# A change to a kernel

A Trainium2 kernel in raw Bass. Each change is traced through the code before it is run; then its result is given, and at the end why.

## The inputs

From the reference program:

~~~python
kernel_name = 'mk_gnn_resnorm_d1_gnn_r32_6c48cc'
~~~

The reference program's inputs, by name, type and shape:

~~~text
x: float32 [3125, 128]
src: int32 [100000]
dst: int32 [100000]
L0_gnn_Wq: float32 [2, 128, 128]
L0_gnn_bq: float32 [2, 128]
L0_gnn_Wk: float32 [2, 128, 128]
L0_gnn_bk: float32 [2, 128]
L0_gnn_Wv: float32 [2, 128, 128]
L0_gnn_bv: float32 [2, 128]
L0_gnn_Wo: float32 [2, 128, 128]
L0_gnn_bo: float32 [2, 128]
L0_gnn_Wpos: float32 [2, 128, 128]
L0_gnn_bpos: float32 [2, 128]
L0_gnn_Wdeg: float32 [2, 1, 128]
L0_gnn_bdeg: float32 [2, 128]
L0_gnn_ln1_g: float32 [2, 128]
L0_gnn_ln1_b: float32 [2, 128]
L0_gnn_ln2_g: float32 [2, 128]
L0_gnn_ln2_b: float32 [2, 128]
L0_gnn_W1: float32 [2, 128, 512]
L0_gnn_b1: float32 [2, 512]
L0_gnn_W2: float32 [2, 512, 128]
L0_gnn_b2: float32 [2, 128]
~~~

## The kernel

This version passes the check below. Parts that the changes do not touch are left out, as marked.

~~~python
import math
import numpy as np
import concourse.bass as bass
from concourse import mybir
from contextlib import ExitStack
F32 = mybir.dt.float32
BF16 = mybir.dt.bfloat16
I32 = mybir.dt.int32
ALU = mybir.AluOpType
ACT = mybir.ActivationFunctionType
AX = mybir.AxisListType
N, E, D, H, L, FF = 3125, 100000, 128, 8, 2, 512
HD = D // H
P = 128
NT = -(-N // P)
NLAST = N - (NT - 1) * P
GC = 8
GE = GC * P
WHOLE = E // GE
SECOND = GE // 2
FIRST = E - WHOLE * GE - SECOND
# ... lines 22 to 29 stand in the diff
FC = FF // P
LO = 64
HI = -(-N // (2 * LO)) * 2
# ... lines 33 to 37 left out
HOTS = 3
# ... lines 39 to 47 left out
FIRST_SLOT, SLOT_END = 18, 42
NSLOT = SLOT_END - FIRST_SLOT
# ... lines 50 to 53 left out
SCALE = float(HD) ** 0.5
# ... lines 55 to 61 left out
assert 2 * SLOT_END % TURN == 0 and 2 * SLOT_END + 10 < NG and 2 * FIRST_SLOT % TURN_OF_DVE == 0 and 2 * SLOT_END % TURN_OF_DVE == 0 and 2 * PAD >= NSLOT and NT % UN == 0 and 0 < FIRST <= SECOND and HB % 2 == 0 and ER < EC and NG % SLOTS == 3
def gnn_program(nc, x_d, src_d, dst_d, W, out_d):
    ctx = ExitStack()
    with ctx:
        def sb(name, shape, dt=F32):
            return ctx.enter_context(nc.sbuf_tensor(name, shape, dt))
        def sem(name):
            return ctx.enter_context(nc.semaphore(name))
        def spread(ap, axis, n):
            new = ap.unsqueeze(axis)
            shape = list(new.shape)
            shape[axis] = n
            return new.broadcast_to(shape)
        def sems(name, n=L):
            return [sem(f"{name}{i}") for i in range(n)]
        x = sb("x", [P, NT, D])
        qkv = sb("qkv", [P, NT, 3 * D])
        q_parts = sb("q_parts", [P, NT, 3 * D], BF16)
# ... lines 80 to 86 stand in the diff
        dist = sb("dist", [P, GE], BF16)
        hotT = sb("hotT", [P, 2, GE], BF16)
        hot = sb("hot", [P, 2, GC, P])
        prod = sb("prod", [P, GE])
        dots = sb("dots", [P, GC * H])
        not_nan = sb("not_nan", [P, GC * H])
        clipped = sb("clipped", [P, GC * H])
        att = sb("att", [P, GC * H])
        msg = sb("msg", [P, 2, GC, MW])
# ... lines 96 to 100 left out
        lane_row = sb("lane_row", [P, P])
        neg_base = sb("neg_base", [P, NT])
        neg_node = sb("neg_node", [P, NT])
# ... lines 104 to 146 left out
        src_i, dst_i, src_f, dst_f, dst_back = row_buf(0, I32), row_buf(1, I32), row_buf(2), row_buf(6), row_buf(7)
# ... lines 148 to 157 left out
        def carve(at, *shape):
            names = " ".join(f"d{k}" for k in range(len(shape)))
            sizes = {f"d{k}": n for k, n in enumerate(shape)}
            return qf[:, at:at + math.prod(shape)].rearrange(f"p ({names}) -> p {names}", **sizes)
# ... lines 162 to 164 left out
        count_bufs = [kv_flat[:, 3 * GE + i * EC:3 * GE + (i + 1) * EC] for i in range(3)]
        lo_i, hi_i = (buf.bitcast(I32) for buf in count_bufs[0:2])
        src_lo = count_bufs[2].bitcast(BF16).rearrange("p (c two) -> p c two", two=2)
        src_hi = hotT[:, :, :].rearrange("p b e -> p (b e)")[:, 0:2 * EC].rearrange("p (c two) -> p c two", two=2)
        src_ci = prod[:, 0:EC].bitcast(I32)
        zT_all = acc[:, :, 0:D]
        self_dots, self_ok, self_clip, self_scores = (
            msg[:, 0, :, :].rearrange("p c n -> p (c n)")[:, k * NT * H:(k + 1) * NT * H] for k in range(4))
        hid_slot = sb("hid_slot", [P, FF])
        ag, agT, x2, x3, z1T, z2, z2T = ([one[:, :]] for one in one_of_each.values())
        z1 = [z[:, 0, :]]
        x2_of = [x2[0], x2_odd[:, :]]
        hid = [hid_slot[:, :]]
# ... lines 178 to 185 stand in the diff
        kv_first = ([ps[:, kv_banks[t // 2], t % 2 * 2 * D:(t % 2 + 1) * 2 * D] for t in range(EARLY_KV)] +
                    [ps[:, kv_banks[(t - EARLY_KV + 4) % 6], 0:2 * D] for t in range(EARLY_KV, NT)])
        def bank(b, n):
            return ps[:, b, 0:n]
        in_slot = {"agT": bank(5, P), "o": bank(5, P), "z1T": bank(5, P), "h": [ps[:, 6, c * P:(c + 1) * P] for c in range(FC)],
                   "y": bank(6, P), "z2T": bank(4, P), "qkv": bank(4, 3 * D)}
        in_tail = {"agT": bank(7, P), "o": bank(1, P), "z1T": bank(7, P), "h": [bank(2 + c, P) for c in range(FC)],
                   "y": bank(0, P), "z2T": bank(7, P), "kv": bank(3, 2 * D), "q": bank(6, D)}
# ... lines 194 to 199 stand in the diff
        consts = sem("consts")
        src_in = sem("src_in")
        edges_in = sem("edges_in")
# ... lines 203 to 206 left out
        chain = sem("chain")
        src_rows = sem("src_rows")
        rows_T = sem("rows_T")
# ... lines 210 to 216 stand in the diff
        pair_ps = sem("pair_ps")
        tab_ready = sem("tab_ready")
        sq_ready = sem("sq_ready")
        sq_sum = sem("sq_sum")
        deg_sd = sem("deg_sd")
        f_ps = sem("f_ps")
# ... lines 223 to 247 left out
        kv_in = [sems(f"kv_in{l}_", SLOTS) for l in range(L)]
        dist_done = sems("dist_done")
# ... lines 250 to 255 left out
        exp_done = sems("exp_done")
        msg_done = sems("msg_done")
# ... lines 258 to 290 left out
        numbers_read = sem("numbers_read")
        h_part = sems("h_part")
        hid_part = sems("hid_part")
# ... lines 294 to 300 stand in the diff
            read = {}
            def word(d):
                if d not in read:
                    w = eng.value_load(pair_tab[0:1, bass.ds(base + d + 2, 1)], min_val=0, max_val=MAXPAIRS * WORD + WORD - 1)
                    least = 0 if isinstance(base, int) and base + d < 0 else 1
                    read[d] = (eng.snap((w >> WORD_BITS).with_bounds(min_val=least, max_val=MAXPAIRS)),
                               eng.snap((w & (WORD - 1)).with_bounds(min_val=1, max_val=MAXPAIRS + TOFF)))
                return read[d]
# ... lines 309 to 311 left out
        def after(eng, semaphore, n):
            if not isinstance(n, int) or n > 0:
                eng.wait_ge(semaphore, n)
        def chunks_of(g):
            return -(-edges_of(g)[1] // P) if isinstance(g, int) else GC
# ... lines 317 to 322 stand in the diff
            return g // 2 - FIRST_SLOT
        def slot_tile(eng, j):
# ... lines 325 to 329 left out
        def settle(eng):
            eng.wait_ge(consts, NCONST)
# ... lines 332 to 342 left out
        def at(t):
            return bass.ds(t, 1)
# ... lines 345 to 347 left out
        def _(sp):
            sp.dma_start(src_ci[:, 0:ER], src_d[0:P * ER].rearrange("(p c) -> p c", c=ER)).then_inc(src_in, 16)
            sp.wait_ge(pad_clear, 1)
            sp.dma_start(src_ci[0:EREST, ER:ER + 1], src_d[P * ER:E].rearrange("(p c) -> p c", c=1)).then_inc(src_in, 16)
            for rows, d in ((src_i, src_d), (dst_i, dst_d)):
                sp.dma_start(rows[3:NG, :], d[FIRST + SECOND + GE:E].rearrange("(g e) -> g e", e=GE)).then_inc(edges_in, 16)
            sp.wait_ge(rows_clear, 2)
            for rows, d in ((src_i, src_d), (dst_i, dst_d)):
                sp.dma_start(rows[2:3, :], d[FIRST + SECOND:FIRST + SECOND + GE].rearrange("(g e) -> g e", g=1)).then_inc(edges_in, 16)
                sp.dma_start(rows[1:2, 0:SECOND], d[FIRST:FIRST + SECOND].rearrange("(g e) -> g e", g=1)).then_inc(edges_in, 16)
                sp.dma_start(rows[0:1, 0:FIRST], d[0:FIRST].rearrange("(g e) -> g e", g=1)).then_inc(edges_in, 16)
            for l in range(L):
                after(sp, f_done, l)
                def load(to, what, done=raw_in):
                    sp.dma_start(to, what).then_inc(done[l], 16)
# ... lines 363 to 372 left out
            for l in range(L):
                load(wo[:, l, :], W["Wo"][l], kept_in)
# ... lines 375 to 380 stand in the diff
                sp.dma_start(table[:, a:b, :], qkv[:, a:b, D:3 * D]).then_inc(tab_out, 16)
            sp.wait_ge(tab_ready, 1)
            for l in range(L):
                def store(t, s):
                    if l < L - 1:
                        to = kv_tab[l + 1][t * P:(t + 1) * P, :] if isinstance(t, int) else kv_tab[l + 1][bass.ds(t * P, P), :]
                        sp.dma_start(to, qkv[:, at(t), D:3 * D].rearrange("p o d -> p (o d)")).then_inc(row_out[l], 16)
                    else:
                        to = out_d[t * P:(t + 1) * P, :] if isinstance(t, int) else out_tab[bass.ds(t * P, P), :]
                        sp.dma_start(to, z2[s]).then_inc(row_out[l], 16)
                def stored(n):
                    if not isinstance(n, int) or n > 0:
                        wait_for_number(sp, row_out[l], 16 * n)
                def ready(n):
                    wait_for_number(sp, next_done if l < L - 1 else z2_done[l], n)
# ... lines 396 to 406 stand in the diff
                        ready(n + 1)
                        stored(n)
                        store(slot_tile(sp, n), 0)
                start = tail_start(sp)
                with sp.If(start < NT - TAIL):
                    with sp.Fori(start, NT - TAIL) as done:
                        n = early_number(sp, done)
                        ready(n + 1)
                        stored(n)
                        store(early_tile(sp, done), 0)
                n = tail_number(sp)
                stored(n)
                if l == L - 1:
                    sp.dma_start(out_d[P:N, :], out_tab[P:N, :]).then_inc(tab_out, 16)
                ready(n + 1)
                store(0, 0)
                if l == L - 1:
                    stored(n + TAIL)
                    sp.wait_ge(tab_out, 16 * NU + 16)
        @block.gpsimd
        def _(pool):
# ... lines 428 to 430 left out
            pool.memset(ident[:, :], 0.0).then_inc(consts, 1)
            pool.wait_ge(consts, 1)
            pool.affine_select(out=ident[:, :], in_=ident[:, :], compare_op=ALU.not_equal, fill=1.0, base=0,
                               pattern=[[-1, P]], channel_multiplier=1).then_inc(consts, 1)
            pool.memset(ones[:, :], 1.0).then_inc(consts, 1)
            pool.memset(shared[:, :], 1.0 / P).then_inc(consts, 1)
            pool.memset(is_node[:, :], 1.0).then_inc(consts, 1)
            pool.memset(zeros[:, :], 0.0).then_inc(consts, 1)
            pool.wait_ge(consts, 6)
            nc.gpsimd.tensor_tensor(centre[:, :], ident[:, :], shared[:, :], ALU.subtract).then_inc(consts, 1)
            pool.affine_select(out=is_node[:, :], in_=is_node[:, :], compare_op=ALU.is_ge, fill=0.0, base=N - 1,
                               pattern=[[-P, NT]], channel_multiplier=-1).then_inc(consts, 1)
            pool.affine_select(out=opened_before[:, :], in_=ones[0:NG, 0:NG], compare_op=ALU.is_ge, fill=0.0, base=-NG,
                               pattern=[[1, NG]], channel_multiplier=1).then_inc(consts, 1)
            pool.memset(mirror[:, :], 0.0).then_inc(consts, 1)
            pool.wait_ge(consts, 10)
            pool.affine_select(out=mirror[:, :], in_=mirror[:, :], compare_op=ALU.not_equal, fill=1.0, base=1 - NG,
                               pattern=[[1, NG]], channel_multiplier=1).then_inc(consts, 1)
            pool.iota(neg_node[:, :], pattern=[[-P, NT]], base=0, channel_multiplier=-1,
                      allow_small_or_imprecise_dtypes=True).then_inc(consts, 1)
            pool.iota(lane_row[:, :], pattern=[[1, P]], base=0, channel_multiplier=0,
# ... lines 452 to 457 stand in the diff
                    pool.wait_ge(cols_read, 2)
                else:
                    pool.wait_ge(tab_ready, 1)
                    wait_for_number(pool, row_out[l - 1], 16 * (tail_number(pool) + TAIL))
                for g in range(NG):
# ... lines 463 to 465 left out
                    elif l == 0 and g == SLOTS - 1:
                        pool.wait_ge(npair_ready, 1)
                    for c in range(chunks_of(g)):
                        pool.indirect_dma_start(kv[:, u, c, :], None, kv_tab[l][:, :],
                                                bass.IndirectOffsetOnAxis(ap=src_idx[:, c, at(g)], axis=0)).then_inc(kv_in[l][u], 16)
        @block.scalar
        def _(act):
            links = [0]
            def link(ins):
                links[0] += 1
                ins.then_inc(act_chain, 1)
                act.wait_ge(act_chain, links[0])
            def stats_sd():
                act.wait_ge(mv_done, 3)
                nc.scalar.activation(sd[:, :], var[:, :], ACT.Sqrt, bias=eps_col[:, :]).then_inc(sd_done, 1)
            def normalise(t):
                after(act, tp_done, t - UN + 1)
                nc.scalar.activation(z[:, t % UN, :], x[:, t, :], ACT.Identity,
                                     bias=nmr[:, at(t)], scale=rstd[:, at(t)]).then_inc(z_done, 1)
# ... lines 485 to 487 left out
            act.wait_ge(edges_in, 128)
            act.wait_ge(rows_clear, 3)
# ... lines 490 to 495 stand in the diff
            nc.scalar.activation(dst_col[:, :, :].rearrange("p (b c) g -> p b (c g)", b=2), ps[:, 2:4, 0:4 * NG], ACT.Copy).then_inc(cols_read, 1)
            stats_sd()
            def fold_cols(l):
                act.wait_ge(f_ps, 3 * l + 1)
                nc.scalar.activation(posT, ps[:, 5, 0:P], ACT.Copy).then_inc(f_act, 1)
                link(nc.scalar.activation(cvec[:, 0:1], ps[:, 5, P:P + 1], ACT.Identity, bias=vecs[:, l, 4:5]))
                link(nc.scalar.activation(cvec[:, 1:2], cvec[:, 0:1], ACT.Identity, bias=vecs[:, l, 5:6]))
                nc.scalar.activation(c_bc, shared[:, :], ACT.Copy, scale=cvec[:, 1:2])
                nc.scalar.activation(wd_bc, ones[:, :], ACT.Copy, scale=vecs[:, l, 6:7]).then_inc(f_act, 1)
            def fold_scaled(l):
                act.wait_ge(f_ps, 3 * l + 2)
                nc.scalar.activation(w_scaled, ps[:, 6, 0:3 * D], ACT.Copy, scale=vecs[:, l, 0:1]).then_inc(f_act, 1)
            def fold_kept(l):
                act.wait_ge(f_ps, 3 * l + 3)
                nc.scalar.activation(wfold[:, l, :], ps[:, 7, 0:3 * D], ACT.Copy)
                nc.scalar.activation(degw[:, l, :], ps[:, 5, 0:3 * D], ACT.Copy)
                nc.scalar.activation(b1f[:, l, :], ps[:, 6, 0:FC], ACT.Copy)
                nc.scalar.activation(w1g[:, l, :], w1, ACT.Copy, scale=vecs[:, l, 2:3]).then_inc(f_done, 1)
# ... lines 514 to 519 left out
            for t in range(NT):
# ... lines 521 to 523 left out
                nc.scalar.activation(zT_all[:, t, :], tp_first[t % 2], ACT.Copy).then_inc(zT_done, 1)
            act.wait_ge(sq_sum, 1)
            nc.scalar.activation(dcol[:, 1:2], ps[:, 7, 0:1], ACT.Sqrt, scale=1.0 / (N - 1)).then_inc(deg_sd, 1)
            for l in range(L):
                def copy_agT(n, s, banks):
                    act.wait_ge(agT_ps[l], n + 1)
                    nc.scalar.activation(agT[s], banks["agT"], ACT.Copy).then_inc(agT_done[l], 1)
                def inverse_root(n, s, which, moments, log, scale):
# ... lines 532 to 534 left out
                    nc.scalar.activation(spot[:, s, which, 9:10], spot[:, s, which, 8:9], ACT.Exp, scale=-0.5).then_inc(scale, 1)
# ... lines 536 to 539 left out
                def copy_z1T(n, s, banks):
                    act.wait_ge(z1T_ps[l], n + 1)
                    nc.scalar.activation(z1T[s], banks["z1T"], ACT.Copy).then_inc(z1T_done[l], 1)
                def gelu(n, s, banks):
                    act.wait_ge(h_ps[l], n + 1)
                    for c in range(FC):
                        last = nc.scalar.activation(hid[s][:, c * P:(c + 1) * P], banks["h"][c], ACT.Gelu, bias=b1f[:, l, c:c + 1])
                    last.then_inc(h_done[l], 1)
                def copy_z2T(n, s, banks):
                    if l < L - 1:
                        act.wait_ge(z2T_ps, n + 1)
                        nc.scalar.activation(z2T[s], banks["z2T"], ACT.Identity, bias=1.0).then_inc(z2T_done, 1)
# ... lines 552 to 558 left out
                for i in range(NU):
# ... lines 560 to 562 left out
                    nc.scalar.activation(q_parts[:, tb, 0:D], qkv[:, tb, 0:D], ACT.Copy).then_inc(q_part[0], 1)
                for i in range(NU):
                    tb = slice(UN * i, UN * i + UN)
                    act.wait_ge(q_rest, l * NU + i + 1)
                    nc.scalar.activation(q_parts[:, tb, D:2 * D], acc[:, tb, 0:D], ACT.Copy).then_inc(q_part[1], 1)
                    if l == 0 and i < 2:
                        (fold_cols, fold_scaled)[i](1)
                act.sem_inc(hotT_used[l], 2)
# ... lines 571 to 584 stand in the diff
                def weights(u, g):
# ... lines 586 to 602 stand in the diff
                    if even and runs(slot, 2):
                        scale_x3(slot - 2, 0)
                    weights(u, g)
                    if odd and runs(slot, 0):
                        scale_x2(slot, 0)
                    if even and runs(slot, 1):
                        gelu_only()
                        gelu(slot - 1, 0, in_slot)
                    if even and runs(slot, 2):
                        copy_z2T(slot - 2, 0, in_slot)
                    if even and runs(slot, 0):
                        copy_agT(slot, 0, in_slot)
# ... lines 615 to 638 stand in the diff
                        n = early_number(act, done)
                        copy_agT(n, 0, in_slot)
                        scale_x2(n, 0)
# ... lines 642 to 651 left out
                for c in range(FC):
                    act.wait_ge(h_part[l], c + 1)
                    nc.scalar.activation(hid[0][:, c * P:(c + 1) * P], in_tail["h"][c], ACT.Gelu, bias=b1f[:, l, c:c + 1]).then_inc(hid_part[l], 1)
# ... lines 655 to 658 left out
        def _(dve):
            links = [0]
            def link(ins):
                links[0] += 1
                ins.then_inc(chain, 1)
                dve.wait_ge(chain, links[0])
            def tile_stats(t):
                nc.vector.bn_stats(stats[:, at(t), :], x[:, at(t), :]).then_inc(st_done, 1)
            def variance():
# ... lines 668 to 672 left out
                nc.vector.scalar_tensor_tensor(out=gap2[:, :], in0=half_gap[:, :], scalar=0.25, in1=half_gap[:, :],
                                               op0=ALU.mult, op1=ALU.mult).then_inc(mv_done, 1)
# ... lines 675 to 696 left out
            def hot_block(k):
                dve.wait_ge(hot_used, k + 1)
                for hots, parts, n in ((hot_lo, src_lo, LO), (hot_hi, src_hi, HI)):
                    last = nc.vector.tensor_tensor(hots[k % HOTS].rearrange("p c (n two) -> p c n two", two=2),
# ... lines 701 to 715 left out
            def slot_words_out():
# ... lines 717 to 734 left out
                last = slot_row[:, NSLOT:NSLOT + 1]
# ... lines 736 to 789 left out
            dve.wait_ge(tab_ready, 1)
            for l in range(L):
# ... lines 792 to 795 left out
                with blocks() as i:
# ... lines 797 to 800 left out
                    nc.vector.tensor_tensor(prod[:, 0:UN * D].rearrange("p (t d) -> p t d", d=D), qkv[:, tb, 0:D],
                                            qkv[:, tb, D:2 * D], ALU.mult).then_inc(self_prod, 1)
                    dve.wait_ge(q_part[0], l * NU + i + 1)
                    nc.vector.tensor_tensor(rest(tb), qkv[:, tb, 0:D], q_parts[:, tb, 0:D], ALU.subtract).then_inc(q_rest, 1)
                    dve.wait_ge(self_prod, l * NU + i + 1)
                    nc.vector.tensor_reduce(self_dots[:, bass.ds(UN * H * i, UN * H)],
                                            prod[:, 0:UN * D].rearrange("p (n d) -> p n d", d=HD), AX.X, ALU.add).then_inc(self_dot, 1)
                dve.wait_ge(self_dot, l * NU + NU + 1)
                nc.vector.tensor_tensor(self_ok, self_dots, self_dots, ALU.is_equal)
                nc.vector.tensor_scalar(self_clip, self_dots, CLIP * SCALE, -CLIP * SCALE, ALU.min, ALU.max).then_inc(self_mask, 1)
                dve.wait_ge(self_mask, l + 1)
                nc.vector.tensor_tensor(self_scores, self_clip, self_ok, ALU.mult).then_inc(self_att, 1)
                with blocks() as i:
                    tb = bass.ds(UN * i, UN)
                    dve.wait_ge(q_part[1], l * NU + i + 1)
                    nc.vector.tensor_tensor(q_parts[:, tb, 2 * D:3 * D], rest(tb), q_parts[:, tb, D:2 * D], ALU.subtract).then_inc(q_part[2], 1)
                dve.wait_ge(q_part[2], l * NU + NU)
                dve.wait_ge(self_exp, l + 1)
                with blocks() as i:
                    tb = bass.ds(UN * i, UN)
                    nc.vector.tensor_tensor(acc[:, tb, 0:D].rearrange("p t (h d) -> p t h d", d=HD),
                                            qkv[:, tb, 2 * D:3 * D].rearrange("p t (h d) -> p t h d", d=HD),
# ... lines 823 to 829 stand in the diff
                    dve.wait_ge(agg_done[l], end)
                    dve.wait_ge(evac_done[l], end + 1)
                    nc.vector.tensor_tensor(acc[:, at(t), :], acc[:, at(t), :],
                                            agg.unsqueeze(1), ALU.add).then_inc(evac_done[l], 1)
# ... lines 834 to 840 stand in the diff
                        with dve.Fori(a + 1, b) as pr:
                            dve.wait_ge(agg_done[l], pr)
# ... lines 843 to 845 left out
                def share_out(t, n, s):
                    nc.vector.reciprocal(rsum[:, s, :], acc[:, at(t), D:MW].rearrange("p o h -> p (o h)")).then_inc(rs_done[l], 1)
                    dve.wait_ge(rs_done[l], n + 1)
                    nc.vector.tensor_tensor(ag[s].rearrange("p (h d) -> p h d", d=HD),
                                            acc[:, at(t), 0:D].rearrange("p o (h d) -> p (o h) d", d=HD),
                                            spread(rsum[:, s, :], 2, HD), ALU.mult).then_inc(ag_done[l], 1)
# ... lines 852 to 858 left out
                def add_attention(t, n, s, banks, x2s):
                    dve.wait_ge(o_ps[l], n + 1)
                    nc.vector.tensor_tensor(x2s.unsqueeze(1), x_in_l[:, at(t), :], banks["o"].unsqueeze(1), ALU.add).then_inc(x2_sum[l], 1)
                    moments(n, s, 0, x2s, x2_sum[l], x2_stats[l], x2_moments[l])
                def normalise_x2(n, s, x2s):
                    dve.wait_ge(x2_scale[l], n + 1)
                    nc.vector.tensor_scalar(z1[s], x2s, spot[:, s, 0, 6:7], spot[:, s, 0, 9:10],
                                            ALU.subtract, ALU.mult).then_inc(z1_done[l], 1)
                def add_ffn(t, n, s, banks, x2s):
                    dve.wait_ge(y_ps[l], n + 1)
                    if l < L - 1:
                        nc.vector.tensor_tensor(x1[:, at(t), :], x2s.unsqueeze(1), banks["y"].unsqueeze(1), ALU.add).then_inc(x3_sum[l], 1)
                        moments(n, s, 1, x1[:, at(t), :].rearrange("p o d -> p (o d)"), x3_sum[l], x3_stats[l], x3_moments[l])
                    else:
                        nc.vector.tensor_tensor(x3[s], x2s, banks["y"], ALU.add).then_inc(x3_sum[l], 1)
                        dve.wait_ge(x3_sum[l], n + 1)
                        nc.vector.tensor_tensor(x3[s].unsqueeze(1), x3[s].unsqueeze(1), x[:, at(t), :], ALU.add).then_inc(x3_first, 1)
                        moments(n, s, 1, x3[s], x3_first, x3_stats[l], x3_moments[l])
                def normalise_x3(t, n, s, before=None):
# ... lines 878 to 880 left out
                    else:
                        source = x3[s].unsqueeze(1)
                        before = n if before is None else before
# ... lines 884 to 887 left out
                def next_row(t, n, s, banks, before=None):
                    if l < L - 1:
                        dve.wait_ge(next_ps, n + 1)
                        before = n if before is None else before
# ... lines 892 to 895 left out
                def edge_group(u, i, g, word, d, ahead=True, slot=None):
                    half = msg[:, u % 2, :, :]
                    b, shift = word(d)
                    even, odd = (slot is not None and u % 2 == k for k in (0, 1))
                    nch = chunks_of(g)
                    full, scores = nch * P, nch * H
                    a, last_shift = word(d - 1)
                    one_hot(u, g, tile_of(dve, a, shift), hot_done)
                    dve.wait_ge(kv_in[l][u], 16 * (GC * i + nch))
                    dve.wait_ge(hotT_used[l], b + 2)
                    nc.vector.tensor_tensor(prod[:, 0:full].rearrange("p (c d) -> p c d", d=D), kv[:, u, 0:nch, 0:D],
                                            qd[:, 0:full].rearrange("p (c d) -> p c d", d=D), ALU.mult).then_inc(prod_done[l], 1)
# ... lines 908 to 915 left out
                    nc.vector.tensor_reduce(dots[:, 0:scores], prod[:, 0:full].rearrange("p (n d) -> p n d", d=HD), AX.X, ALU.add).then_inc(dot_done[l], 1)
                    dve.wait_ge(dot_done[l], g + 1)
                    nc.vector.tensor_tensor(not_nan[:, 0:scores], dots[:, 0:scores], dots[:, 0:scores], ALU.is_equal).then_inc(hot_more[l], 1)
                    nc.vector.tensor_scalar(clipped[:, 0:scores], dots[:, 0:scores], CLIP * SCALE, -CLIP * SCALE, ALU.min, ALU.max).then_inc(mask_done[l], 1)
                    dve.wait_ge(mask_done[l], g + 1)
                    nc.vector.tensor_tensor(att[:, 0:scores], clipped[:, 0:scores], not_nan[:, 0:scores], ALU.mult).then_inc(att_done[l], 1)
# ... lines 922 to 927 left out
                    opened = isinstance(g, int) and g == 0
# ... lines 929 to 933 left out
                    if ahead:
                        word(d + 1)
# ... lines 936 to 942 stand in the diff
                        evacuate(a, last_shift)
                    if odd and runs(slot, 1):
# ... lines 945 to 948 left out
                for g in range(SLOTS):
                    edge_group(g, 0, g, word, g)
                with dve.Fori(1, 2 * FIRST_SLOT // SLOTS) as i:
                    word = pair_words(dve, SLOTS * i)
                    for u in range(SLOTS):
                        edge_group(u, i, SLOTS * i + u, word, u, ahead=u < SLOTS - 1)
                word = pair_words(dve, 0)
                for g in range(2 * FIRST_SLOT, 2 * FIRST_SLOT + TURN_OF_DVE):
                    edge_group(g % SLOTS, g // SLOTS, g, word, g, slot=slot_at(g))
                with dve.Fori(2 * FIRST_SLOT // TURN_OF_DVE + 1, 2 * SLOT_END // TURN_OF_DVE) as i:
                    word = pair_words(dve, TURN_OF_DVE * i)
                    number = dve.snap((TURN_OF_DVE // 2 * i - FIRST_SLOT).with_bounds(min_val=TURN_OF_DVE // 2, max_val=NSLOT - TURN_OF_DVE // 2))
# ... lines 961 to 1009 left out
        def _(pe):
            MM = nc.tensor.matmul
# ... lines 1012 to 1014 left out
            def count(k):
                pe.wait_ge(hot_ready, k + 1)
                for c in range(0, HB, 2):
                    last = MM(cnt, hot_lo[k % HOTS][:, c:c + 2, :], hot_hi[k % HOTS][:, c:c + 2, :], start=False, stop=True, skip_group_check=True)
                last.then_inc(hot_used, 1)
            def row_transposes():
                pe.wait_ge(src_rows, 2)
                pe.wait_ge(consts, NCONST)
                for which, bank in ((src_f, 0), (dst_f, 2)):
                    for c in range(GC):
                        last = MM(ps[:, bank + c // 4, (c % 4) * NG:(c % 4 + 1) * NG], which[:, c * P:(c + 1) * P], mirror[:, :], start=True, stop=True)
# ... lines 1026 to 1033 left out
            def fold_transpose(l):
# ... lines 1035 to 1037 left out
                for out, what in ((ps[:, 5, 0:P], ident[:, :]), (ps[:, 5, P:P + 1], vecs[:, l, 1:2])):
                    MM(out, wpos, what, start=True, stop=False)
                    last = MM(out, ident[:, :], what, start=False, stop=True)
# ... lines 1041 to 1052 left out
            def fold_hidden(l):
                for c in range(FC):
                    MM(ps[:, 6, c:c + 1], w1[:, c * P:(c + 1) * P], vecs[:, l, 3:4], start=True, stop=False)
                    last = MM(ps[:, 6, c:c + 1], b1_row[:, c * P:(c + 1) * P], ones[0:1, 0:1], start=False, stop=True)
# ... lines 1057 to 1086 left out
            for t in range(NT):
# ... lines 1088 to 1091 left out
                last = MM(q_first[t], zT_all[:, t, :], wfold[:, 0, 0:D], start=True, stop=True)
                if t % 4 == 3 or t == NT - 1:
                    last.then_inc(q_ps, 1)
# ... lines 1095 to 1097 left out
            for l in range(L):
# ... lines 1099 to 1105 left out
                def project_out(n, s, banks):
                    pe.wait_ge(agT_done[l], n + 1)
                    MM(banks["o"], agT[s], wo[:, l, :], start=True, stop=False)
                    MM(banks["o"], ones[0:1, :], bo_row[:, l, :], start=False, stop=True).then_inc(o_ps[l], 1)
# ... lines 1110 to 1112 left out
                def hidden(n, s, banks):
                    pe.wait_ge(z1T_done[l], n + 1)
                    for c in range(FC):
                        last = MM(banks["h"][c], w1g[:, l, c * P:(c + 1) * P], z1T[s], start=True, stop=True)
                    last.then_inc(h_ps[l], 1)
                def project_ffn(n, s, banks):
                    pe.wait_ge(h_done[l], n + 1)
                    for c in range(FC):
                        MM(banks["y"], hid[s][:, c * P:(c + 1) * P], w2[:, l, c, :], start=(c == 0), stop=False)
                    MM(banks["y"], ones[0:1, :], b2_row[:, l, :], start=False, stop=True).then_inc(y_ps[l], 1)
                def transpose_z2(n, s, banks):
                    if l < L - 1:
                        pe.wait_ge(z2_done[l], n + 1)
                        nc.tensor.transpose(banks["z2T"], z2[s], ident[:, :]).then_inc(z2T_ps, 1)
                def project_next(n, s, banks):
# ... lines 1128 to 1133 stand in the diff
                    def gather_pair(pr, first):
                        t = tile_of(pe, pr, shift)
                        pe.wait_ge(hotT_ready[l], pr + 2)
                        for c in range(chunks_of(g)):
                            for k in range(3):
                                last = MM(qd[:, c * P:(c + 1) * P], hotT[:, bass.ds(pr % 2, 1), c * P:(c + 1) * P],
                                          q_parts[:, at(t), k * D:(k + 1) * D], start=first and c % 4 == 0 and k == 0,
                                          stop=True, skip_group_check=True)
                        last.then_inc(hotT_used[l], 1)
# ... lines 1143 to 1146 left out
                def sum_pair(u, g, pr, first=False):
                    if first:
                        pe.wait_ge(hot_done[l], g + 1)
                    else:
                        pe.wait_ge(hot_more[l], pr + (1 if isinstance(g, int) and g == NG - 1 else 2))
                    pe.wait_ge(evac_done[l], pr + 2)
                    nch = chunks_of(g)
                    for c in range(nch):
                        last = MM(agg, hot[:, u % 2, c, :], msg[:, u % 2, c, :], start=(c == 0), stop=(c == nch - 1))
                        if first and c == 0:
                            last.then_inc(sum_begun[l], 1)
                    last.then_inc(agg_done[l], 1)
                def sum_further(u, g, a, b):
                    with pe.If(b > a + 1):
                        with pe.Fori(a + 1, b) as pr:
                            sum_pair(u, g, pr)
                def tail_biases():
# ... lines 1164 to 1173 stand in the diff
                        hidden(slot - 1, 0, in_slot)
                    if even and runs(slot, 2):
                        transpose_z2(slot - 2, 0, in_slot)
                    if even and runs(slot, 0):
                        transpose_ag(slot, 0, in_slot)
                    if not more:
                        tail_biases()
                    if isinstance(g, int) and g >= NG - 3 and more:
                        spare_products(10 if g == NG - 3 else 4, 6)
                    pe.wait_ge(msg_done[l], g + 1)
                    sum_pair(u, g, word(d - 1)[0], first=True)
                    if even and runs(slot, 1):
                        project_ffn(slot - 1, 0, in_slot)
                    if even and runs(slot, 0):
                        project_out(slot, 0, in_slot)
                    if even and runs(slot, 2):
                        project_next(slot - 2, 0, in_slot)
# ... lines 1191 to 1223 stand in the diff
                    with pe.Fori(start, NT - TAIL) as done:
                        n = early_number(pe, done)
                        for part in (transpose_ag, project_out, transpose_z1, hidden, project_ffn, transpose_z2, project_next):
# ... lines 1227 to 1230 left out
                MM(in_tail["o"], agT[0], wo[:, l, :], start=False, stop=True).then_inc(o_ps[l], 1)
# ... lines 1232 to 1235 left out
                for c in range(FC):
                    MM(in_tail["h"][c], w1g[:, l, c * P:(c + 1) * P], z1T[0], start=True, stop=True).then_inc(h_part[l], 1)
                for c in range(FC):
                    pe.wait_ge(hid_part[l], c + 1)
                    last = MM(in_tail["y"], hid[0][:, c * P:(c + 1) * P], w2[:, l, c, :], start=False, stop=(c == FC - 1))
                last.then_inc(y_ps[l], 1)
                if l < L - 1:
                    spare_products(6, 4)
                transpose_z2(n, 0, in_tail)
                if l < L - 1:
                    pe.wait_ge(z2T_done, n + 1)
                    MM(in_tail["kv"], z2T[0], wfold[:, l + 1, D:3 * D], start=True, stop=True).then_inc(tail_ps, 1)
                    MM(in_tail["q"], z2T[0], wfold[:, l + 1, 0:D], start=True, stop=True).then_inc(tail_ps, 1)
_WEIGHTS = ["Wq", "bq", "Wk", "bk", "Wv", "bv", "Wo", "bo", "Wpos", "bpos", "Wdeg", "bdeg",
            "ln1_g", "ln1_b", "ln2_g", "ln2_b", "W1", "b1", "W2", "b2"]
def kernel(**inputs):
# ... lines 1252 to 1257 left out
    def given(name):
        a = _np.ascontiguousarray(inputs[name])
        arrays[f"in_{name}"] = a
        return nc.dram_tensor(f"in_{name}", a.shape, _mybir.dt.from_np(a.dtype), kind="ExternalInput").ap()
# ... lines 1262 to 1267 left out
~~~

## The check

Each version is built for the chip and then run in the instruction-level simulator with its race detector on. The run must end, and the outputs must be finite and agree with the reference within bounds. A version can fail by a data race, a semaphore race, a deadlock, NaN or inf, wrong values, a read of memory that it has not written, or a refusal by the build. The simulator fills memory that was never written with NaN and refuses most reads of bytes that still belong to an earlier tile.

## Change 1, to the kernel above

~~~diff
--- before.py
+++ after.py
@@ -22,8 +22,8 @@
 NG = WHOLE + 2
 MW = D + H
 SLOTS = 4
-ROWS = 3
-TURN = 2 * ROWS
+ROWS = 4
+TURN = 6
 UN = 5
 TURN_OF_DVE = 4
 NU = NT // UN
@@ -80,7 +80,9 @@
         acc = sb("acc", [P, NT, MW])
         x1 = sb("x1", [P, NT, D])
         kv = sb("kv", [P, SLOTS, GC, 2 * D])
-        dst_rows = sb("dst_rows", [P, ROWS, GE], I32)
+        dst_parts = sb("dst_parts", [NG, 2, GE], BF16)
+        part_rows = sb("part_rows", [2, ROWS, GE], BF16)
+        both = sb("both", [2, P], BF16)
         dst_col = sb("dst_col", [P, GC, NG])
         src_idx = sb("src_idx", [P, GC, NG], I32)
         pair_tab = sb("pair_tab", [1, NG + 2], I32)
@@ -178,8 +180,7 @@
         ps = ctx.enter_context(nc.psum_tensor("ps", [P, 8, 512], F32))
         qd = ps[:, 0:2, :].rearrange("p b n -> p (b n)")
         agg = ps[:, 2, 0:MW]
-        lanes = ps[:, 3, 0:P]
-        shares = ps[:, 7, 0:GC * H].rearrange("p (c h) -> p c h", h=H)
+        spread_rows = ps[:, 3:8:4, :]
         cnt = ps[:, 4, 0:2 * HI]
         tp_first = [ps[:, u, 0:P] for u in range(2)]
         kv_banks = (2, 3, 5, 6, 0, 1)
@@ -194,6 +195,7 @@
         q_first = [ps[:, t // 4 % 4, t % 4 * D:(t % 4 + 1) * D] for t in range(NT)]
         kv_tab = [nc.dram_tensor(f"kv_tab{l}", [NT * P, 2 * D], F32) for l in range(L)]
         out_tab = nc.dram_tensor("out_tab", [NT * P, D], F32)
+        part_tab = nc.dram_tensor("part_tab", [NG, 2, GE], BF16)
         pad_clear = sem("pad_clear")
         rows_clear = sem("rows_clear")
         refs_done = sem("refs_done")
@@ -210,7 +212,10 @@
         cols_read = sem("cols_read")
         hot_ready = sem("hot_ready")
         hot_used = sem("hot_used")
-        rows_in = [sems(f"rows_in{l}_", ROWS) for l in range(L)]
+        rows_in = sems("rows_in", ROWS)
+        rows_spread = sems("rows_spread")
+        parts_done = sem("parts_done")
+        parts_out = sem("parts_out")
         dst_away = sem("dst_away")
         ext_ready = sem("ext_ready")
         npair_ready = sem("npair_ready")
@@ -294,7 +299,7 @@
         tail_ps = sem("tail_ps")
         tail_q_done = sem("tail_q_done")
         block = ctx.enter_context(nc.Block())
-        NCONST = 14
+        NCONST = 15
         RAW_LOADS = 16
         KEPT_LOADS = 4
         def pair_words(eng, base):
@@ -317,6 +322,8 @@
         def edges_of(g):
             row = NG - 1 - g
             return ((0, FIRST), (FIRST, SECOND))[row] if row < 2 else (FIRST + SECOND + (row - 2) * GE, GE)
+        def rows_of_lane(r):
+            return (NG - 1 - r) // ROWS + 1
         def runs(slot, back):
             return slot is not None and (not isinstance(slot, int) or 0 <= slot - back < NSLOT)
         def slot_at(g):
@@ -375,6 +382,8 @@
                 load(w2[:, l, :, :], W["W2"][l].rearrange("(c p) n -> p c n", p=P), kept_in)
                 load(bo_row[:, l, :], W["bo"][l:l + 1, :], kept_in)
                 load(b2_row[:, l, :], W["b2"][l:l + 1, :], kept_in)
+            sp.wait_ge(parts_done, 2)
+            sp.dma_start(part_tab[:, :, :], dst_parts[:, :, :]).then_inc(parts_out, 16)
             table = kv_tab[0][:, :].rearrange("(t p) d -> p t d", p=P)
             for a, b in zip(TAB_PIECES, TAB_PIECES[1:]):
                 sp.wait_ge(kv_done, b)
@@ -396,11 +405,12 @@
                 for g in range(NG):
                     r = g % ROWS
                     if g >= ROWS:
-                        sp.wait_ge(exp_done[l], max(1, g - ROWS))
+                        sp.wait_ge(rows_spread[l], g - ROWS + 1)
                     elif l:
-                        sp.wait_ge(exp_done[l - 1], NG)
-                    first, n = edges_of(g)
-                    sp.dma_start(dst_rows[:, r, 0:n], dst_d[first:first + n].partition_broadcast(P)).then_inc(rows_in[l][r], 16)
+                        sp.wait_ge(rows_spread[l - 1], NG)
+                    elif g == 0:
+                        sp.wait_ge(parts_out, 16)
+                    sp.dma_start(part_rows[:, r, :], part_tab[NG - 1 - g, :, :]).then_inc(rows_in[r], 16)
                     k, step = divmod(g - 9, 2)
                     if step == 0 and FIRST_SLOT <= k < SLOT_END:
                         n = k - FIRST_SLOT
@@ -452,6 +462,9 @@
                       allow_small_or_imprecise_dtypes=True).then_inc(consts, 1)
             pool.iota(neg_base[:, :], pattern=[[-P, NT]], base=0, channel_multiplier=0,
                       allow_small_or_imprecise_dtypes=True).then_inc(consts, 1)
+            pool.memset(both[:, :], 1.0).then_inc(consts, 1)
+            pool.wait_ge(parts_done, 1)
+            nc.gpsimd.tensor_tensor(dst_parts[:, 1, :], dst_f, dst_parts[:, 0, :], ALU.subtract).then_inc(parts_done, 1)
             for l in range(L):
                 if l == 0:
                     pool.wait_ge(tab_out, 16 * NU)
@@ -490,6 +503,8 @@
             nc.scalar.activation(src_f, src_i, ACT.Copy).then_inc(src_rows, 1)
             nc.scalar.activation(dst_f, dst_i, ACT.Copy).then_inc(src_rows, 1)
             nc.scalar.activation(dst_back, dst_i, ACT.Abs, bias=last_col[0:NG, :]).then_inc(dst_away, 1)
+            act.wait_ge(src_rows, 2)
+            nc.scalar.activation(dst_parts[:, 0, :], dst_f, ACT.Copy).then_inc(parts_done, 1)
             act.wait_ge(rows_T, 1)
             nc.scalar.activation(src_idx[:, :, :].rearrange("p (b c) g -> p b (c g)", b=2), ps[:, 0:2, 0:4 * NG], ACT.Relu).then_inc(cols_read, 1)
             act.wait_ge(rows_T, 2)
@@ -571,14 +586,14 @@
                 act.sem_inc(hotT_ready[l], 1)
                 if l == 0:
                     act.wait_ge(tab_ready, 1)
-                def one_hots(word, d, r, n):
+                def one_hots(word, d, g):
                     a = word(d - 1)[0]
                     b, shift = word(d)
-                    act.wait_ge(rows_in[l][r], 16 * (n + 1))
+                    act.wait_ge(rows_spread[l], g + 1)
                     with act.Fori(a, b) as pr:
                         t = tile_of(act, pr, shift)
                         act.wait_ge(hotT_ready[l], pr + 1)
-                        nc.scalar.activation(dist[:, :], dst_rows[:, r, :], ACT.Abs, bias=neg_node[:, at(t)]).then_inc(dist_done[l], 1)
+                        nc.scalar.activation(dist[:, :].rearrange("p (b e) -> p b e", b=2), spread_rows, ACT.Abs, bias=neg_node[:, at(t)]).then_inc(dist_done[l], 1)
                         act.wait_ge(dist_done[l], pr + 1)
                         act.wait_ge(hotT_used[l], pr + 1)
                         nc.scalar.activation(hotT[:, bass.ds(pr % 2, 1), :], dist[:, :], ACT.Relu, bias=1.0, scale=-1.0).then_inc(hotT_ready[l], 1)
@@ -586,17 +601,16 @@
                     act.wait_ge(att_done[l], g + 1)
                     nch = chunks_of(g)
                     scores = att[:, 0:nch * H].rearrange("p (c h) -> p c h", h=H)
-                    nc.scalar.activation(msg[:, u % 2, 0:nch, D:MW], scores, ACT.Exp, scale=1.0 / SCALE)
-                    nc.scalar.activation(shares[:, 0:nch, :], scores, ACT.Exp, scale=1.0 / SCALE).then_inc(exp_done[l], 1)
+                    nc.scalar.activation(msg[:, u % 2, 0:nch, D:MW], scores, ACT.Exp, scale=1.0 / SCALE).then_inc(exp_done[l], 1)
                 act.wait_ge(self_att, l + 1)
                 nc.scalar.activation(acc[:, :, D:MW], self_scores.rearrange("p (t h) -> p t h", h=H), ACT.Exp,
                                      scale=1.0 / SCALE).then_inc(self_exp, 1)
                 word = pair_words(act, 0)
-                one_hots(word, 0, 0, 0)
+                one_hots(word, 0, 0)
                 if l == 0:
                     fold_kept(1)
-                one_hots(word, 1, 1, 0)
-                def edge_group(word, d, g, u, r, n, slot=None):
+                one_hots(word, 1, 1)
+                def edge_group(word, d, g, u, slot=None):
                     even, odd = (slot is not None and u % 2 == k for k in (0, 1))
                     if even and runs(slot, 1):
                         copy_z1T(slot - 1, 0, in_slot)
@@ -615,24 +629,24 @@
                     if even and runs(slot, 1):
                         log_and_exp()
                     if not isinstance(g, int) or g + 2 < NG:
-                        one_hots(word, d + 2, r, n)
+                        one_hots(word, d + 2, g + 2)
                 for g in range(TURN):
-                    edge_group(word, g, g, g, (g + 2) % ROWS, (g + 2) // ROWS)
+                    edge_group(word, g, g, g)
                 with act.Fori(1, 2 * FIRST_SLOT // TURN) as i:
                     word = pair_words(act, TURN * i)
                     for u in range(TURN):
-                        edge_group(word, u, TURN * i + u, u, (u + 2) % ROWS, TURN // ROWS * i + (u + 2) // ROWS)
+                        edge_group(word, u, TURN * i + u, u)
                 word = pair_words(act, 0)
                 for g in range(2 * FIRST_SLOT, 2 * FIRST_SLOT + TURN):
-                    edge_group(word, g, g, g, (g + 2) % ROWS, (g + 2) // ROWS, slot=slot_at(g))
+                    edge_group(word, g, g, g, slot=slot_at(g))
                 with act.Fori(2 * FIRST_SLOT // TURN + 1, 2 * SLOT_END // TURN) as i:
                     word = pair_words(act, TURN * i)
                     number = act.snap((TURN // 2 * i - FIRST_SLOT).with_bounds(min_val=TURN // 2, max_val=NSLOT - TURN // 2))
                     for u in range(TURN):
-                        edge_group(word, u, TURN * i + u, u, (u + 2) % ROWS, TURN // ROWS * i + (u + 2) // ROWS, slot=number + u // 2)
+                        edge_group(word, u, TURN * i + u, u, slot=number + u // 2)
                 word = pair_words(act, 0)
                 for g in range(2 * SLOT_END, NG):
-                    edge_group(word, g, g, g, (g + 2) % ROWS, (g + 2) // ROWS, slot=slot_at(g))
+                    edge_group(word, g, g, g, slot=slot_at(g))
                 start = tail_start(act)
                 with act.If(start < NT - TAIL):
                     with act.Fori(start, NT - TAIL) as done:
@@ -823,7 +837,6 @@
                                             spread(acc[:, tb, D:MW], 3, HD), ALU.mult).then_inc(self_msg, 1)
                 dve.wait_ge(self_msg, l * NU + NU)
                 dve.wait_ge(f_done, L)
-                link(nc.vector.tensor_copy(lanes, lane_row[:, :]))
                 dve.sem_inc(evac_done[l], 2)
                 def evacuate(end, shift):
                     t = tile_of(dve, end - 1, shift)
@@ -834,7 +847,7 @@
                 def one_hot(u, g, t, done):
                     nch = chunks_of(g)
                     nc.vector.scalar_tensor_tensor(out=hot[:, u % 2, 0:nch, :], in0=dst_col[:, 0:nch, at(g)].broadcast_to([P, nch, P]),
-                                                   scalar=neg_base[:, at(t)], in1=spread(lanes, 1, nch),
+                                                   scalar=neg_base[:, at(t)], in1=spread(lane_row[:, :], 1, nch),
                                                    op0=ALU.add, op1=ALU.is_equal).then_inc(done[l], 1)
                 def further_tiles(u, g, a, b, shift):
                     with dve.If(b > a + 1):
@@ -936,7 +949,7 @@
                     dve.wait_ge(exp_done[l], g + 1)
                     nc.vector.tensor_tensor(half[:, 0:nch, 0:D].rearrange("p c (h d) -> p c h d", d=HD),
                                             kv[:, u, 0:nch, D:2 * D].rearrange("p c (h d) -> p c h d", d=HD),
-                                            spread(shares[:, 0:nch, :], 3, HD), ALU.mult).then_inc(msg_done[l], 1)
+                                            spread(half[:, 0:nch, D:MW], 3, HD), ALU.mult).then_inc(msg_done[l], 1)
                     if even and runs(slot, 0):
                         dve.wait_ge(ag_done[l], slot + 1)
                     if not opened:
@@ -1128,6 +1141,14 @@
                     if l < L - 1:
                         pe.wait_ge(z2T_done, n + 1)
                         MM(banks["qkv"], z2T[s], wfold[:, l + 1, :], start=True, stop=True).then_inc(next_ps, 1)
+                def spread_row(u, g, n, before):
+                    r = u % ROWS
+                    pe.wait_ge(rows_in[r], 16 * (l * rows_of_lane(r) + n + 1))
+                    if not (isinstance(g, int) and g == 0):
+                        pe.wait_ge(dist_done[l], before)
+                    for h in range(2):
+                        last = MM(spread_rows[:, h, :], both[:, :], part_rows[:, r, h * (GE // 2):(h + 1) * (GE // 2)], start=True, stop=True)
+                    last.then_inc(rows_spread[l], 1)
                 def gather_q(u, g, a, b, shift):
                     if not (isinstance(g, int) and g == 0):
                         pe.wait_ge(prod_done[l], g)
@@ -1164,10 +1185,12 @@
                     pe.wait_ge(prod_done[l], NG)
                     MM(in_tail["o"], ones[0:1, :], bo_row[:, l, :], start=True, stop=False)
                     MM(in_tail["y"], ones[0:1, :], b2_row[:, l, :], start=True, stop=False)
-                def pe_group(u, g, word, d, more=True, slot=None):
+                def pe_group(u, g, i, word, d, more=2, slot=None):
                     even, odd = (slot is not None and u % 2 == k for k in (0, 1))
                     if more:
                         gather_q(u + 1, g + 1, word(d)[0], *word(d + 1))
+                    if more > 1:
+                        spread_row(u + 2, g + 2, i + (u + 2) // ROWS, word(d + 1)[0])
                     if not (isinstance(g, int) and g == 0):
                         sum_further(u + 1, g - 1, word(d - 2)[0], word(d - 1)[0])
                     if even and runs(slot, 1):
@@ -1191,33 +1214,39 @@
                     if odd and runs(slot, 0):
                         transpose_z1(slot, 0, in_slot)
                 word = pair_words(pe, 0)
+                if l == 0:
+                    pe.wait_ge(tab_ready, 1)
+                    spread_row(0, 0, 0, 0)
                 pe.wait_ge(q_part[2], l * NU + NU)
+                if l:
+                    spread_row(0, 0, 0, 0)
                 gather_q(0, 0, word(-1)[0], *word(0))
+                spread_row(1, 1, 0, word(0)[0])
                 for g in range(SLOTS):
-                    pe_group(g, g, word, g)
+                    pe_group(g, g, 0, word, g)
                 pe.wait_ge(f_done, L)
                 with pe.Fori(1, 2 * FIRST_SLOT // SLOTS) as i:
                     word = pair_words(pe, SLOTS * i)
                     for u in range(SLOTS):
-                        pe_group(u, SLOTS * i + u, word, u)
+                        pe_group(u, SLOTS * i + u, i, word, u)
                 word = pair_words(pe, 0)
                 for g in range(2 * FIRST_SLOT, 2 * FIRST_SLOT + SLOTS):
-                    pe_group(g % SLOTS, g, word, g, slot=slot_at(g))
+                    pe_group(g % SLOTS, g, g // SLOTS, word, g, slot=slot_at(g))
                 with pe.Fori(2 * FIRST_SLOT // SLOTS + 1, 2 * SLOT_END // SLOTS) as i:
                     word = pair_words(pe, SLOTS * i)
                     number = pe.snap((SLOTS // 2 * i - FIRST_SLOT).with_bounds(min_val=SLOTS // 2, max_val=NSLOT - SLOTS // 2))
                     for u in range(SLOTS):
-                        pe_group(u, SLOTS * i + u, word, u, slot=number + u // 2)
+                        pe_group(u, SLOTS * i + u, i, word, u, slot=number + u // 2)
                 word = pair_words(pe, 0)
                 for g in range(2 * SLOT_END, 2 * SLOT_END + SLOTS):
-                    pe_group(g % SLOTS, g, word, g, slot=slot_at(g))
+                    pe_group(g % SLOTS, g, g // SLOTS, word, g, slot=slot_at(g))
                 with pe.Fori(2 * SLOT_END // SLOTS + 1, NG // SLOTS) as i:
                     word = pair_words(pe, SLOTS * i)
                     for u in range(SLOTS):
-                        pe_group(u, SLOTS * i + u, word, u)
+                        pe_group(u, SLOTS * i + u, i, word, u)
                 word = pair_words(pe, 0)
                 for g in range(NG // SLOTS * SLOTS, NG):
-                    pe_group(g % SLOTS, g, word, g, more=g < NG - 1)
+                    pe_group(g % SLOTS, g, g // SLOTS, word, g, more=NG - 1 - g)
                 sum_further(NG - 1, NG - 1, word(NG - 2)[0], word(NG - 1)[0])
                 start = tail_start(pe)
                 with pe.If(start < NT - TAIL):
~~~

### Trace

1. Hunks in order.
   - `ROWS` goes 3 to 4, and `TURN` stays 6.
   - `dst_rows` [128, 3, 1024] I32 goes. `dst_parts` [99, 2, 1024] BF16, `part_rows` [2, 4, 1024] BF16 and `both` [2, 128] BF16 arrive.
   - `lanes` (bank 3) and `shares` (bank 7) go. `spread_rows = ps[:, 3:8:4, :]`, banks 3 and 7 whole, arrives.
   - DRAM `part_tab` is new.
   - `rows_in` becomes four semaphores shared by both layers. `rows_spread`, `parts_done` and `parts_out` are new.
   - `NCONST` is 15, and `rows_of_lane` is new.
   - SP stores `dst_parts` to `part_tab` and loads `part_rows` from it.
   - GpSimd sets `both` and computes the low part; ACT computes the high part.
   - ACT `one_hots` reads `spread_rows`; `weights` loses its second Exp.
   - DVE drops the `lanes` copy, reads `lane_row`, and reads exponents from `half`.
   - PE gains `spread_row`, called for groups 0 and 1 up front and g+2 inside `pe_group`.

2. Geometry. E = 100000, WHOLE = 97, SECOND = 512, FIRST = 160, NG = 99, NT = 25. SBUF per partition loses 3·4096 = 12288 bytes and gains 4096 + 8192 + 256 = 12544, about 256 more. Growth is negligible.

3. Are the split parts exact? Ids reach 3124. bf16 has 8 significant bits, so the high part is off by at most 8, and that small integer remainder is exact in bf16. The matmul of two rows by ones sums in fp32 in PSUM, so `spread_rows` holds the exact id. Operands: K = 2 at partition 0, M = 128, N = 512 fp32, exactly one bank, as the Trainium skill's PSUM page requires. Both operands are bf16. Legal.

4. Who writes the new operands first? ACT writes `dst_parts[:, 0, :]` after `act.wait_ge(src_rows, 2)`, and GpSimd writes `[:, 1, :]` after `parts_done` 1. SP stores after `parts_done` 2, and loads after `parts_out` 16. `part_rows[:, r, :]` and `part_tab[NG - 1 - g, :, :]` are both [2, 1024]. `both` is memset under `consts`; PE waits for `NCONST` = 15 in `row_transposes`. Closed. The clearing of short rows' tails is in omitted lines.

5. Row ring counts. Row r serves g = r, r+4, ...; `rows_of_lane(0)` = (98)//4+1 = 25, and `rows_of_lane(3)` = 95//4+1 = 24. That is 25+25+25+24 = 99. At layer 1, g = 0 PE waits 16·26 on `rows_in[0]`: 25 loads of layer 0 plus one. SP refills at g ≥ 4 after `rows_spread` ≥ g−3, meaning g−4 is spread; layer 1's first four wait for 99. One load per semaphore is in flight, so partial counts cannot mix. In the middle, i = 5, u = 3: `pe_group` of g = 23 spreads 25, with i + 5//4 = 6 and r = 5 % 4 = 1; 25 = 4·6+1. Last: g = 96 has more = 2 and spreads 98; g = 97 has more = 1 and spreads none. Agrees.

6. Is a spread overwritten before ACT finishes with it? `spread_row(1, 1, 0, word(0)[0])` waits `dist_done` ≥ the pair end of group 0. Inside `pe_group(g)`, group g+2 waits `word(d + 1)[0]`, the end of g+1. Every Abs over the previous row has then completed. This closes `dist` only; other readers of banks 3 and 7 need their own check.

7. Who else reads bank 7 near the start of layer 0? `fold_kept(l)`: `nc.scalar.activation(wfold[:, l, :], ps[:, 7, 0:3 * D], ACT.Copy)`, after `f_ps` ≥ 3l+3. For l = 1 it runs in ACT's layer-0 stream between `one_hots(word, 0, 0)` and `one_hots(word, 1, 1)`. Before the change ACT itself wrote bank 7 later (`shares`), behind its own `dist_done` waits in `one_hots(word, 1, 1)`. Now PE writes it.

8. Does anything hold PE off bank 7 until that copy? The first write is `spread_row(0, 0, 0, 0)`, after `tab_ready` and `rows_in[0]`. `one_hots(word, 0, 0)` waits `rows_spread` ≥ 1, and `fold_kept(1)` comes after it. So PE's row-0 write of bank 7, columns 0 to 511, is complete before ACT copies columns 0 to 383. Could the folding matmuls come after spread 0 on PE? Group 0's `gather_q` follows almost at once on printed lines, and group 1's needs `one_hots(word, 1, 1)`, behind `fold_kept(1)`. The fold must therefore be before `pe_group(0)`. Its call is in omitted lines, which sit before spread 0; then bank 7 holds destination ids when `wfold[:, 1, :]` is filled. Those are finite wrong weights.

9. The second write is `spread_row(1, 1, 0, word(0)[0])`, right after `gather_q(0, ...)`. What has PE waited for?
   - `q_part[2]` and `hotT_ready` up to group 0's last Relu.
   - `rows_in[1]`.
   - `dist_done` up to group 0's last Abs.

   Each ACT signal among these precedes `fold_kept(1)` in ACT's stream. The signal after the copy is `f_done`, incremented on `w1g`. DVE waits on it before `dve.sem_inc(evac_done[l], 2)`, but `gather_q` and `spread_row` do not read `evac_done`. PE's own `pe.wait_ge(f_done, L)` stands after all four opening `pe_group` calls. So PE's second write to bank 7 and ACT's read of `ps[:, 7, 0:3 * D]` are ordered by nothing. ACT must still finish the last Relu and then copy, while PE needs only that Relu and its matmuls. The Trainium skill's PSUM page says a TensorE write and a ScalarE access on one bank and quadrant collide even at different addresses.

10. Does `gather_q(0)` order it indirectly? For g = 0 it skips `prod_done`, and its `hotT_ready` ≥ pr+2 is met by the Relu of pair pr. That Relu precedes the copy, so it gives no edge.

11. Remaining places. The DVE product reads `half[:, 0:nch, D:MW]` after `exp_done` g+1, with the Exp writing the same columns, so that closes. The one-hot reads `lane_row`, an SBUF constant. The removed `link` on DVE took an increment and its wait together, leaving later link counts consistent. In the tail, agT goes to bank 7 and kv to bank 3; by then the last `dist` feeds `hotT_ready`, which PE has waited on for its gather, so that closes.

12. Weighing. The layer-1 fold in bank 7 lost its protection. On the printed order it is overwritten (wrong finite values, visible only when outputs are compared), and the next spread write is unordered with ACT's read on every schedule. The race detector meets the latter while the kernel runs, early in layer 0, before any comparison. The forecast is a data race on PSUM bank 7, with wrong values as the runner-up.

Verdict before the run: it fails with a data race (chance of passing: 5 in 100).

### Result

The version failed with a data race.

~~~text
PsumBankConflict: PSUM bank conflict (core 0): PE WRITE(ps) and the earlier Activation READ(ps) both use PSUM bank 7, partitions 0-31, and nothing orders them: the earlier instruction is Activation instruction #92 and engine PE is only synchronized with Activation instructions through #91.
Prior Instruction I-6965 : ACT Activation wait:S[f_ps]>=6 out=[dt.float32@wfold_set+384:[[768, 128], [1, 384]]] in=[dt.float32@ps_set+3584:[[4096, 128], [1, 384]], 0, 1, 0] func=ActivationFunctionType.Copy 
Current Instruction I-19613 :  PE Matmult out=[dt.float32@ps_set+3584:[[4096, 128], [1, 512]]] in=[dt.bfloat16@part_rows_set+1536:[[4096, 2], [1, 512]], dt.bfloat16@both_set:[[128, 2], [1, 128]]] start_tensor_calc=True stop_tensor_calc=True tile_size=(32, 128) tile_position=(0, 0)  update:S[rows_spread0]++1
~~~

## Trying a fix

Steps 7 to 9 found this. ACT #92 is `fold_kept(1)` reading `ps[:, 7, 0:3 * D]`; the PE write, `part_rows` offset 1536, is row 1's second half. Spread 0 likewise must follow the copy, so the copy moves ahead of `one_hots(word, 0, 0)` and PE waits for it.

~~~diff
--- before.py
+++ after.py
@@ -607,7 +607,7 @@
                                      scale=1.0 / SCALE).then_inc(self_exp, 1)
                 word = pair_words(act, 0)
-                one_hots(word, 0, 0)
                 if l == 0:
                     fold_kept(1)
+                one_hots(word, 0, 0)
                 one_hots(word, 1, 1)
                 def edge_group(word, d, g, u, slot=None):
@@ -1217,4 +1217,5 @@
                 if l == 0:
                     pe.wait_ge(tab_ready, 1)
+                    pe.wait_ge(f_done, L)
                     spread_row(0, 0, 0, 0)
                 pe.wait_ge(q_part[2], l * NU + NU)
~~~

`f_done` reaches `L` only on the `w1g` activation behind the copy, so every spread now follows that copy, and its source is intact. The copy needs `f_ps` 6, whose matmuls likely stand in left-out lines before PE's first spread; if they stood later, both engines would deadlock. No count changes and no space is added. The remaining risk is a hidden race on bank 3, bank 7 or a row buffer; the printed waits seem to cover them. Chance of passing: 84 in 100.

The patched version passed the check.

The pass confirms that the ordering closes the reported race and lets the run end with outputs that agree; the patched version was not run on a chip. It cures the fault. It gives up the early start of layer 0's first spread: PE now waits until ACT has passed its `q_parts` copies and the fold. The forecast guessed at left-out lines for the fold matmuls. The later `pe.wait_ge(f_done, L)` adds nothing now.

## Why change 1 failed

The deciding rule is in the message and on the Trainium skill's PSUM page: an unordered TensorE write and ScalarE read on one bank and quadrant can collide. The passing kernel wrote bank 7 at this stage from ACT itself (`shares`), later in the copy's own queue and behind ACT's own waits on `dist_done`, which cover the copy. A chip could be harmed if the two accesses overlap in time, with `PSUM_COLLISION` or wrong weights (not run).

The trace in hindsight. Steps 9 and 10 decided it and hold: step 9 named the pair and the missing order, and step 10 closed the one indirect path.

Step 8 rests partly on left-out lines: where PE issues the fold matmuls of layer 1. Its second fault, spread 0 overwriting bank 7 before `wfold[:, 1, :]` is filled, would show only in the comparison of outputs, which the failing run did not reach. The patched version does not have it, because both the copy and PE's wait for it now stand ahead of spread 0. Its run ended, so the matmuls that bring `f_ps` to 6 stand before spread 0 on PE's queue. The patch adds only a wait there, so they stand before it in change 1 too, and step 8's overwrite of bank 7 before the copy follows. A wait before the second spread alone would have left this fault in place.

To carry over. When a PSUM bank's writer moves from one engine to another, list every earlier access to that bank by an engine other than the new writer, in the quadrants it writes, and find what makes the new write wait for each, directly or through another engine.
